# Faster start and finish of the fused LoRA-FFN and MoE kernel: fp32 products for the first weight pieces, new lot order, split final drain and store

A Trainium2 kernel in raw Bass, reviewed for correctness before it was run.

## The reference

~~~python
import numpy as np
import jax
import jax.numpy as jnp
def _softmax(x, axis=-1):
    return jax.nn.softmax(x, axis=axis)
def _gelu(x):
    return jax.nn.gelu(x, approximate=True)
def _silu(x):
    return jax.nn.silu(x)
def _sigmoid(x):
    return jax.nn.sigmoid(x)
def _layernorm(x, axis=-1, eps=1e-05):
    m = jnp.mean(x, axis=axis, keepdims=True)
    v = jnp.var(x, axis=axis, keepdims=True)
    return (x - m) / jnp.sqrt(v + eps)
def _scatter_add(tgt, idx, src, axis=0):
    return tgt.at[idx].add(src)
def _segment_sum(src, seg, n):
    return jax.ops.segment_sum(src, seg, n)
kernel_name = 'mk_adaln_ffn_d1_seqx_r4_67fd82'
def setup_inputs(seed: int=0):
    np.random.seed(seed)
    _w = jnp.asarray
    def _rec_inputs():
        import jax
        import jax.numpy as jnp
        _rk = jax.random.key(seed)
        x = -0.0003929 + 0.9999 * jax.random.normal(jax.random.fold_in(_rk, 1), (2, 1024, 256), jnp.float32)
        _lenS = 1024 - jax.random.randint(jax.random.fold_in(_rk, 7), (2,), 0, max(1, 1024 // 4) + 1, jnp.int32)
        _lenS2 = 1024 - jax.random.randint(jax.random.fold_in(_rk, 8), (2,), 0, max(1, 1024 // 4) + 1, jnp.int32)
        itok_B_0_7 = jax.random.randint(jax.random.fold_in(_rk, 11), (2,), 0, 8, jnp.int32)
        return (x, itok_B_0_7)
    x, itok_B_0_7 = _rec_inputs()
    def _L0_cond_setup():
        import jax, jax.numpy as jnp
        import numpy as np
        B, S, D, F = (32, 128, 256, 1024)
        R_COMMON, R_DOMAIN, E = (16, 16, 8)
        ALPHA = 2.0
        def _expert_lora(x, expert_ids, Wa, Wb):
            Ab = Wa[expert_ids]
            Bb = Wb[expert_ids]
            low = jnp.einsum('bsd,brd->bsr', x, Ab)
            return ALPHA * jnp.einsum('bsr,bor->bso', low, Bb)
        key = jax.random.key(seed)
        ks = jax.random.split(key, 12)
        sd = lambda k, shape: jax.random.normal(k, shape, dtype=jnp.float32) * (1.0 / np.sqrt(shape[-1]))
        return {'hidden_states': jax.random.normal(ks[0], (B, S, D), dtype=jnp.float32), 'expert_ids': jax.random.randint(ks[1], (B,), 0, E, dtype=jnp.int32), 'wi': sd(ks[2], (F, D)), 'wo': sd(ks[3], (D, F)), 'common_wi_a': sd(ks[4], (R_COMMON, D)), 'common_wi_b': sd(ks[5], (F, R_COMMON)), 'common_wo_a': sd(ks[6], (R_COMMON, F)), 'common_wo_b': sd(ks[7], (D, R_COMMON)), 'experts_wi_a': sd(ks[8], (E, R_DOMAIN, D)), 'experts_wi_b': sd(ks[9], (F, R_DOMAIN)) * jnp.ones((E, 1, 1)) * 0.0 + sd(ks[9], (E, F, R_DOMAIN)), 'experts_wo_a': sd(ks[10], (E, R_DOMAIN, F)), 'experts_wo_b': sd(ks[11], (E, D, R_DOMAIN))}
    _L0_cond_all = _L0_cond_setup()
    _L0_cond_in = {k: v for k, v in _L0_cond_all.items() if k in ('wi', 'wo', 'common_wi_a', 'common_wi_b', 'common_wo_a', 'common_wo_b', 'experts_wi_a', 'experts_wi_b', 'experts_wo_a', 'experts_wo_b')}
    del _L0_cond_all
    def _L0_ffn_setup():
        import jax, jax.numpy as jnp
        import numpy as np
        B, T, H = (8, 512, 256)
        F = 1024
        E = 8
        TOP_K = 2
        key = jax.random.key(seed)
        ks = jax.random.split(key, 6)
        s_h = 1.0 / np.sqrt(H)
        s_f = 1.0 / np.sqrt(F)
        return {'hidden_states': jax.random.normal(ks[0], (B, T, H), dtype=jnp.float32), 'gate_w': jax.random.uniform(ks[1], (H, E), minval=-s_h, maxval=s_h, dtype=jnp.float32), 'w1': jax.random.uniform(ks[2], (E, H, F), minval=-s_h, maxval=s_h, dtype=jnp.float32), 'b1': jax.random.uniform(ks[3], (E, F), minval=-s_h, maxval=s_h, dtype=jnp.float32), 'w2': jax.random.uniform(ks[4], (E, F, H), minval=-s_f, maxval=s_f, dtype=jnp.float32), 'b2': jax.random.uniform(ks[5], (E, H), minval=-s_f, maxval=s_f, dtype=jnp.float32)}
    _L0_ffn_all = _L0_ffn_setup()
    _L0_ffn_in = {k: v for k, v in _L0_ffn_all.items() if k in ('gate_w', 'w1', 'b1', 'w2', 'b2')}
    del _L0_ffn_all
    return {'x': x, 'itok_B_0_7': itok_B_0_7, 'L0_cond_wi': _L0_cond_in['wi'], 'L0_cond_wo': _L0_cond_in['wo'], 'L0_cond_common_wi_a': _L0_cond_in['common_wi_a'], 'L0_cond_common_wi_b': _L0_cond_in['common_wi_b'], 'L0_cond_common_wo_a': _L0_cond_in['common_wo_a'], 'L0_cond_common_wo_b': _L0_cond_in['common_wo_b'], 'L0_cond_experts_wi_a': _L0_cond_in['experts_wi_a'], 'L0_cond_experts_wi_b': _L0_cond_in['experts_wi_b'], 'L0_cond_experts_wo_a': _L0_cond_in['experts_wo_a'], 'L0_cond_experts_wo_b': _L0_cond_in['experts_wo_b'], 'L0_ffn_gate_w': _L0_ffn_in['gate_w'], 'L0_ffn_w1': _L0_ffn_in['w1'], 'L0_ffn_b1': _L0_ffn_in['b1'], 'L0_ffn_w2': _L0_ffn_in['w2'], 'L0_ffn_b2': _L0_ffn_in['b2']}
def reference(x, itok_B_0_7, L0_cond_wi, L0_cond_wo, L0_cond_common_wi_a, L0_cond_common_wi_b, L0_cond_common_wo_a, L0_cond_common_wo_b, L0_cond_experts_wi_a, L0_cond_experts_wi_b, L0_cond_experts_wo_a, L0_cond_experts_wo_b, L0_ffn_gate_w, L0_ffn_w1, L0_ffn_b1, L0_ffn_w2, L0_ffn_b2):
    import jax
    import jax.numpy as jnp
    def _L0_cond_ref(hidden_states, expert_ids, wi, wo, common_wi_a, common_wi_b, common_wo_a, common_wo_b, experts_wi_a, experts_wi_b, experts_wo_a, experts_wo_b):
        import jax, jax.numpy as jnp
        import numpy as np
        B, S, D, F = (32, 128, 256, 1024)
        R_COMMON, R_DOMAIN, E = (16, 16, 8)
        ALPHA = 2.0
        def _expert_lora(x, expert_ids, Wa, Wb):
            Ab = Wa[expert_ids]
            Bb = Wb[expert_ids]
            low = jnp.einsum('bsd,brd->bsr', x, Ab)
            return ALPHA * jnp.einsum('bsr,bor->bso', low, Bb)
        x = hidden_states
        hidden_i = jnp.einsum('bsd,fd->bsf', x, wi)
        hidden_i += ALPHA * jnp.einsum('bsr,fr->bsf', jnp.einsum('bsd,rd->bsr', x, common_wi_a), common_wi_b)
        hidden_i += _expert_lora(x, expert_ids, experts_wi_a, experts_wi_b)
        hidden_i = jax.nn.relu(hidden_i)
        hidden_o = jnp.einsum('bsf,df->bsd', hidden_i, wo)
        hidden_o += ALPHA * jnp.einsum('bsr,dr->bsd', jnp.einsum('bsf,rf->bsr', hidden_i, common_wo_a), common_wo_b)
        hidden_o += _expert_lora(hidden_i, expert_ids, experts_wo_a, experts_wo_b)
        return hidden_o
    def _L0_ffn_ref(hidden_states, gate_w, w1, b1, w2, b2):
        import jax, jax.numpy as jnp
        import numpy as np
        B, T, H = (8, 512, 256)
        F = 1024
        E = 8
        TOP_K = 2
        b, t, h = hidden_states.shape
        seq_rep = hidden_states.mean(axis=1)
        router_logits = seq_rep @ gate_w
        probs = jax.nn.softmax(router_logits.astype(jnp.float32), axis=-1)
        top_w, top_i = jax.lax.top_k(probs, TOP_K)
        top_w = top_w / top_w.sum(axis=-1, keepdims=True)
        top_w = top_w.astype(hidden_states.dtype)
        combine = jnp.zeros((b, E), dtype=hidden_states.dtype)
        combine = combine.at[jnp.arange(b)[:, None], top_i].set(top_w)
        out = jnp.zeros_like(hidden_states)
        for e in range(E):
            hmid = jax.nn.gelu(jnp.einsum('bth,hf->btf', hidden_states, w1[e]) + b1[e], approximate=False)
            y = jnp.einsum('btf,fh->bth', hmid, w2[e]) + b2[e]
            out = out + combine[:, e][:, None, None] * y
        return out
    x = x + _L0_ffn_ref(_L0_cond_ref(x, itok_B_0_7, L0_cond_wi, L0_cond_wo, L0_cond_common_wi_a, L0_cond_common_wi_b, L0_cond_common_wo_a, L0_cond_common_wo_b, L0_cond_experts_wi_a, L0_cond_experts_wi_b, L0_cond_experts_wo_a, L0_cond_experts_wo_b), L0_ffn_gate_w, L0_ffn_w1, L0_ffn_b1, L0_ffn_w2, L0_ffn_b2)
    return x
_drawn_inputs = setup_inputs
def setup_inputs(seed=0):
    import zlib
    import numpy as np
    out = dict(_drawn_inputs(seed))
    spreads = {}
    factors = {'L0_ffn_b1': 7.306, 'L0_ffn_b2': 6.188}
    for name, (base, spread) in spreads.items():
        noise = np.random.default_rng([zlib.crc32(name.encode()), seed]).standard_normal(out[name].shape)
        drawn = base * np.exp(spread * noise) if base else spread * noise
        out[name] = jnp.asarray(drawn.astype(out[name].dtype))
    for name, factor in factors.items():
        out[name] = (out[name] * factor).astype(out[name].dtype)
    return out
~~~

## The kernel before

This version passed the check below.

~~~python
from contextlib import ExitStack
import concourse.bass as bass
from concourse import mybir
F32 = mybir.dt.float32
F32R = mybir.dt.float32r
BF16 = mybir.dt.bfloat16
I32 = mybir.dt.int32
ALU = mybir.AluOpType
ACT = mybir.ActivationFunctionType
AX_X = mybir.AxisListType.X
P = 128
TOK = 512
LAG = 2
NH = LAG + 1
ALPHA = 2.0
TOP_K = 2
def build(nc, ids, xT, wiT, woT, lora, gate, w1, w2, b12, outT):
    D, NTOK = xT.shape
    F = wiT.shape[1]
    E = w1.shape[0]
    NB = ids.shape[1]
    KD = D // P
    FB = F // P
    CH = NTOK // NB // TOK
    NCH = NB * CH
    WCOL = 2 * KD * F
    DOWN = KD * F
    QCOL = WCOL // 4
    NQ = 4
    LR = lora.shape[1]
    G = LR // 3
    LCOL = lora.shape[2]
    assert QCOL == F and KD == 2 and FB == 8 and NB == 2 and CH == 2 and D == 2 * P
    N_COND = NCH * FB
    N_STEP = N_COND + NCH * TOP_K * FB
    def step_info(s):
        if s < N_COND:
            g, f = divmod(s, FB)
            return g, g, g // CH, 0, f, f == 0, f == FB - 1
        g, i = divmod(s - N_COND, TOP_K * FB)
        k, f = divmod(i, FB)
        return NCH + g, g, g // CH, k, f, i == 0, i == TOP_K * FB - 1
    def last_step(g):
        return FB * (g + 1) - 1 if g < NCH else N_COND + TOP_K * FB * (g - NCH + 1) - 1
    EXPERT_REGION = {(0, 0): 2, (0, 1): 0, (1, 0): 1, (1, 1): 2}
    REGION_FREE = {(0, 0): 0, (0, 1): last_step(CH - 1) + 1, (1, 0): N_COND,
                   (1, 1): last_step(NCH + CH - 1) - FB + 1}
    def region(s):
        _, _, b, k, _, _, _ = step_info(s)
        return b if s < N_COND else EXPERT_REGION[b, k]
    def up_piece(b, kd, f0, width):
        return b, kd * F + f0, width
    def down_piece(b, i):
        return b, DOWN + i * TOK, TOK
    Q, H = F // 4, F // 2
    PIECES = [up_piece(0, 0, 0, Q), up_piece(0, 1, 0, Q), up_piece(0, 0, Q, Q), up_piece(0, 1, Q, Q),
              down_piece(0, 0), up_piece(0, 0, H, H), up_piece(0, 1, H, H),
              down_piece(0, 1), down_piece(0, 2), down_piece(0, 3)]
    ROW0 = len(PIECES)
    PIECES += [up_piece(1, 0, 0, H), up_piece(1, 1, 0, H), up_piece(1, 0, H, H), up_piece(1, 1, H, H)]
    PIECES += [down_piece(1, i) for i in range(4)]
    SPARE = 2 * KD
    PIECE_BANK = [0, 1, 2, 3, SPARE, 2, 3, SPARE, 2, 3] + [SPARE] * (len(PIECES) - ROW0)
    def pieces_until(b, col, width):
        return max(n for n, (pb, at, w) in enumerate(PIECES) if pb == b and at < col + width and col < at + w) + 1
    def piece_before(n):
        return max((m for m in range(n) if PIECE_BANK[m] == PIECE_BANK[n]), default=None)
    UP_A, UP_B, DOWN_B, DOWN_A = 0, D, D + F, 2 * D + F
    LOTS = [[("A", UP_A, D), ("B", UP_B, Q)], [("B", UP_B + Q, H - Q)],
            [("B", DOWN_B, D), ("A", DOWN_A, Q)], [("B", UP_B + H, F - H)], [("A", DOWN_A + Q, F - Q)]]
    VECTOR_LOTS = (0, 1)
    def lot_cols(i):
        return slice(LOTS[i][0][1], LOTS[i][-1][1] + LOTS[i][-1][2])
    def lots_of(n):
        _, at, w = PIECES[n]
        if at < DOWN:
            a, b = (UP_A, D), (UP_B + at % F, w)
        else:
            a, b = (DOWN_A + (at - DOWN) // D * P, w // D * P), (DOWN_B, D)
        return [i for i, lot in enumerate(LOTS)
                if any(x < at + w and at < x + y for _, at, w in lot for x, y in (a, b))]
    X_AT = {2: 1, 12: 2, 18: 3}
    LORA_AT = {3: 0, 4: 1, 5: 2, 6: 3, 7: 4}
    PIECES_AT = {1: [5, 6], 2: [7], 3: [8], 4: [9]}
    PIECES_AT.update({s: [n] for s, n in zip((7, 8, 9, 10, 11, 13, 14, 15), range(ROW0, len(PIECES)))})
    EARLY_PRODUCTS = 5
    PRODUCTS_AT = {**PIECES_AT, 0: [5, 6], 1: []}
    ROUTE_AT = {last_step(CH - 1) + 4: 0, last_step(NCH - 1) + 4: 1}
    QUARTER_AT = dict(zip((23, 25, 27, 29, 31, 33, 35, 37,
                           40, 42, 44, 46, 58, 60, 62, 64), range(NB * TOP_K * NQ)))
    DRAIN_AT = {last_step(g) + LAG: g for g in range(2 * NCH - 1)}
    NSUM = 3
    WARM_UP, BRIDGE = 14, 4
    with ExitStack() as ctx:
        def sb(name, shape, dt=F32):
            return ctx.enter_context(nc.sbuf_tensor(name, shape, dt))
        def sem(name):
            return ctx.enter_context(nc.semaphore(name))
        hid_ps = ctx.enter_context(nc.psum_tensor("hid_ps", [P, NH, TOK], F32))
        out_ps = ctx.enter_context(nc.psum_tensor("out_ps", [P, 2 * KD, TOK], F32))
        spare_ps = ctx.enter_context(nc.psum_tensor("spare_ps", [P, TOK], F32))
        x_sb = sb("x_sb", [P, KD, NTOK])
        act_hi = sb("act_hi", [P, NCH, KD, TOK], F32R)
        act_lo = sb("act_lo", [P, NCH, KD, TOK], F32R)
        w_hi = sb("w_hi", [P, 3, WCOL], F32R)
        w_lo = sb("w_lo", [P, 3, WCOL], F32R)
        stage = sb("stage", [P, NQ, QCOL])
        stage_cols = stage[:, :, :].rearrange("p q c -> p (q c)")
        w_sum = sb("w_sum", [P, NSUM, TOK])
        lora_raw = sb("lora_raw", [LR, LCOL])
        lora_st = sb("lora_st", [LR, LCOL], F32R)
        hid = sb("hid", [P, 2, TOK])
        zeros = hid[:, 0, 0:TOK // 2].bitcast(BF16)
        hid_hi = sb("hid_hi", [P, NH, TOK], F32R)
        hid_lo = sb("hid_lo", [P, NH, TOK], F32R)
        gate_sb = sb("gate_sb", [P, KD, E])
        bias_sb = sb("bias_sb", [P, NB, TOP_K, FB + KD])
        tok_sum = sb("tok_sum", [P, NCH, KD])
        rank = sb("rank", [P, E])
        logit = sb("logit", [P, E])
        neg_max = sb("neg_max", [P, 1])
        expo = sb("expo", [P, E])
        exp_sum = sb("exp_sum", [P, 1])
        prob = sb("prob", [P, E])
        key = sb("key", [P, E])
        onehot = sb("onehot", [P, E])
        small = sb("small", [P, 8])
        mix = sb("mix", [P, NB, TOP_K])
        mixed_b2 = sb("mixed_b2", [P, NB, 2, KD])
        chosen = sb("chosen", [P, NB, TOP_K], I32)
        s_gate, s_out = sem("s_gate"), sem("s_out")
        s_x0 = [sem(f"s_x0{kd}") for kd in range(KD)]
        s_x = [None] + [sem(f"s_x{c}") for c in range(1, NCH)]
        s_wi = {f0: sem(f"s_wi{f0}") for f0 in (0, Q, H)}
        s_wo = [sem(f"s_wo{h}") for h in range(2)]
        s_lora = [[sem(f"s_lora{b}{i}") for i in range(len(LOTS))] for b in range(NB)]
        s_stage = [sem(f"s_stage{q}") for q in range(NQ)]
        s_bias = [[sem(f"s_bias{b}{k}") for k in range(TOP_K)] for b in range(NB)]
        s_up = sem("s_up")
        s_down = sem("s_down")
        s_prod = sem("s_prod")
        s_logit = sem("s_logit")
        s_hid = sem("s_hid")
        s_x0hi = sem("s_x0hi")
        s_xhi = sem("s_xhi")
        s_lhi = sem("s_lhi")
        s_whi = sem("s_whi")
        s_qhi = sem("s_qhi")
        s_chi = sem("s_chi")
        s_exp = sem("s_exp")
        s_hhi = sem("s_hhi")
        s_split = sem("s_split")
        s_wsum = sem("s_wsum")
        s_wlo = sem("s_wlo")
        s_qlo = sem("s_qlo")
        s_clo = sem("s_clo")
        s_route = sem("s_route")
        s_nmax = sem("s_nmax")
        s_pick = sem("s_pick")
        s_mix = sem("s_mix")
        s_b2 = sem("s_b2")
        s_fin = sem("s_fin")
        s_x0lo = sem("s_x0lo")
        s_xlo = sem("s_xlo")
        s_llo = [[sem(f"s_llo{b}{i}") for i in range(len(LOTS))] for b in range(NB)]
        s_zero = sem("s_zero")
        s_rank = sem("s_rank")
        def f32(ap):
            return ap.bitcast(F32)
        def chunk(c):
            return slice(c * TOK, (c + 1) * TOK)
        def piece_cols(n):
            return slice(PIECES[n][1], PIECES[n][1] + PIECES[n][2])
        def piece_bank(n):
            bank = spare_ps[:, :] if PIECE_BANK[n] == SPARE else out_ps[:, PIECE_BANK[n], :]
            return bank[:, 0:PIECES[n][2]]
        def lora_lo(eng, b, i):
            for side, at, width in LOTS[i]:
                rows = slice(G, 2 * G) if side == "A" else slice(2 * G, 3 * G)
                part = lora_st[rows, at:at + width]
                yield eng, s_llo[b][i], part, lora_raw[rows, at:at + width]
        block = ctx.enter_context(nc.Block())
        @block.sync
        def _(eng):
            def number(ap):
                return eng.value_load(ap, min_val=0, max_val=E - 1)
            def load_up(f0, f1):
                eng.dma_start(stage[:, 0:KD, f0:f1], wiT[:, f0:f1].rearrange("(k p) f -> p k f", p=P))\
                   .then_inc(s_wi[f0], 16)
            def load_down(h):
                eng.dma_start(stage[:, 2 + h, :].rearrange("p (f d) -> p f d", d=D),
                              woT[h * F // 2:(h + 1) * F // 2, :].rearrange("(f p) d -> p f d", p=P))\
                   .then_inc(s_wo[h], 16)
            def load_lora(b, i, e):
                cols = lot_cols(i)
                eng.dma_start(lora_raw[:, cols], lora[bass.ds(e, 1), :, cols].rearrange("e r c -> (e r) c"))\
                   .then_inc(s_lora[b][i], 16)
            load_up(0, Q)
            e = number(ids[0:1, 0:1])
            load_lora(0, 0, e)
            load_lora(0, 1, e)
            load_up(Q, H)
            load_lora(0, 2, e)
            load_down(0)
            load_lora(0, 3, e)
            load_up(H, F)
            load_lora(0, 4, e)
            load_down(1)
            for c in range(1, NCH):
                eng.dma_start(x_sb[:, :, chunk(c)], xT[:, chunk(c)].rearrange("(k p) t -> p k t", p=P))\
                   .then_inc(s_x[c], 16)
            eng.dma_start(gate_sb[:, :, :], gate.rearrange("(k p) e -> p k e", p=P)).then_inc(s_gate, 16)
            e = number(ids[0:1, 1:2])
            for i in range(len(LOTS)):
                eng.wait_ge(s_llo[0][i], len(LOTS[i]))
                load_lora(1, i, e)
            quarter = 0
            for b in range(NB):
                for k in range(TOP_K):
                    eng.wait_ge(s_pick, TOP_K * b + k + 1)
                    e_bk = number(chosen[0:1, b, k:k + 1])
                    eng.dma_start(bias_sb[:, b, k, :], b12[bass.ds(e_bk, 1), :, :].rearrange("e p c -> (e p) c"))\
                       .then_inc(s_bias[b][k], 16)
                    for q in range(NQ):
                        if quarter < NQ:
                            eng.wait_ge(s_wsum, len(PIECES))
                        else:
                            eng.wait_ge(s_qlo, quarter - NQ + 1)
                        if q < 2:
                            src = w1[bass.ds(e_bk, 1), q * P:(q + 1) * P, :].rearrange("e p f -> (e p) f")
                            dst = stage[:, q, :]
                        else:
                            rows = slice((q - 2) * F // 2, (q - 1) * F // 2)
                            src = w2[bass.ds(e_bk, 1), rows, :].rearrange("e (f p) d -> p (e f) d", p=P)
                            dst = stage[:, q, :].rearrange("p (f d) -> p f d", d=D)
                        eng.dma_start(dst, src).then_inc(s_stage[q], 16)
                        quarter += 1
            for c in range(NCH):
                for kd in range(KD):
                    eng.wait_ge(s_fin, KD * c + kd + 1)
                    eng.dma_start(outT[kd * P:(kd + 1) * P, chunk(c)], x_sb[:, kd, chunk(c)]).then_inc(s_out, 16)
            eng.wait_ge(s_out, 16 * NCH * KD)
        @block.gpsimd
        def _(eng):
            last = []
            def after_last(s, count):
                if last:
                    eng.wait_ge(*last[0])
                last[:] = [(s, count)]
            for e in range(E):
                after_last(s_rank, e + 1)
                eng.memset(rank[:, e:e + 1], float(E - e)).then_inc(s_rank, 1)
            def x_lo(c):
                after_last(s_xlo, c)
                eng.wait_ge(s_xhi, c)
                eng.tensor_tensor(act_lo[:, c, :, :], x_sb[:, :, chunk(c)], f32(act_hi[:, c, :, :]),
                                  ALU.subtract).then_inc(s_xlo, 1)
            def factors_lo(b, i):
                eng.wait_ge(s_lhi, len(LOTS) * b + i + 1)
                for n, (_, s, part, raw) in enumerate(lora_lo(eng, b, i)):
                    after_last(s, n + 1)
                    eng.tensor_tensor(part, raw, f32(part), ALU.subtract).then_inc(s, 1)
            for i in range(len(LOTS)):
                if i not in VECTOR_LOTS:
                    factors_lo(0, i)
            for s in range(N_COND):
                if s in LORA_AT:
                    factors_lo(1, LORA_AT[s])
                if s in X_AT:
                    x_lo(X_AT[s])
        @block.scalar
        def _(eng):
            def x0_hi(kd):
                eng.wait_ge(s_x0[kd], 16)
                eng.activation(act_hi[:, 0, kd, :], x_sb[:, kd, chunk(0)], ACT.Copy).then_inc(s_x0hi, 1)
            def x_hi(c):
                eng.wait_ge(s_x[c], 16)
                eng.activation(act_hi[:, c, :, :], x_sb[:, :, chunk(c)], ACT.Copy).then_inc(s_xhi, 1)
            def lora_hi(b, i):
                eng.wait_ge(s_lora[b][i], 16)
                if b:
                    eng.wait_ge(s_prod, max(n for n in range(ROW0) if i in lots_of(n)) + 1)
                eng.activation(lora_st[:, lot_cols(i)], lora_raw[:, lot_cols(i)], ACT.Copy).then_inc(s_lhi, 1)
            def piece_hi(n):
                eng.wait_ge(s_wsum, n + 1)
                b, _, width = PIECES[n]
                eng.activation(w_hi[:, b, piece_cols(n)], w_sum[:, n % NSUM, 0:width], ACT.Copy).then_inc(s_whi, 1)
            def hidden(s):
                g, c, b, k, f, _, _ = step_info(s)
                eng.wait_ge(s_up, s + 1)
                if s < N_COND:
                    if s >= NH:
                        eng.wait_ge(s_down, s - NH + 1)
                    eng.activation(hid_hi[:, s % NH, :], hid_ps[:, s % NH, :], ACT.Relu).then_inc(s_hid, 1)
                else:
                    eng.wait_ge(s_split, s - 1)
                    if f == 0:
                        eng.wait_ge(s_bias[b][k], 16)
                    eng.activation(hid[:, s % 2, :], hid_ps[:, s % NH, :], ACT.Gelu,
                                   bias=bias_sb[:, b, k, f:f + 1]).then_inc(s_hid, 1)
            def cond_out(g):
                eng.wait_ge(s_down, last_step(g) + 1)
                for kd in range(KD):
                    eng.activation(act_hi[:, g, kd, :], out_ps[:, KD * (g % 2) + kd, :], ACT.Copy,
                                   accum_out=tok_sum[:, g, kd:kd + 1]).then_inc(s_chi, 1)
            def router_exp(b):
                eng.wait_ge(s_nmax, b + 1)
                eng.activation(expo[:, :], logit[:, :], ACT.Exp, bias=neg_max[:, 0:1],
                               accum_out=exp_sum[:, 0:1]).then_inc(s_exp, 1)
            def quarter_hi(n):
                e, q = divmod(n, NQ)
                b, k = divmod(e, TOP_K)
                eng.wait_ge(s_stage[q], 16 * (e + 1))
                if q == 0:
                    eng.wait_ge(s_down, REGION_FREE[b, k])
                scale = 1.0
                if q >= 2:
                    eng.wait_ge(s_mix, TOP_K * b + k + 1)
                    scale = mix[:, b, k:k + 1]
                eng.activation(w_hi[:, EXPERT_REGION[b, k], q * QCOL:(q + 1) * QCOL], stage[:, q, :], ACT.Copy,
                               scale=scale).then_inc(s_qhi, 1)
            for kd in range(KD):
                eng.dma_start(x_sb[:, kd, chunk(0)], xT[kd * P:(kd + 1) * P, chunk(0)]).then_inc(s_x0[kd], 16)
            for kd in range(KD):
                x0_hi(kd)
            for i in range(3):
                lora_hi(0, i)
            for n in range(3):
                piece_hi(n)
            lora_hi(0, 3)
            piece_hi(3)
            for s in range(N_STEP):
                hidden(s)
                if s == 0:
                    piece_hi(4)
                    lora_hi(0, 4)
                for n in PIECES_AT.get(s, ()):
                    piece_hi(n)
                if s in X_AT:
                    x_hi(X_AT[s])
                if s in LORA_AT:
                    lora_hi(1, LORA_AT[s])
                if s in DRAIN_AT and DRAIN_AT[s] < NCH:
                    cond_out(DRAIN_AT[s])
                if s in ROUTE_AT:
                    router_exp(ROUTE_AT[s])
                if s in QUARTER_AT:
                    quarter_hi(QUARTER_AT[s])
        @block.tensor
        def _(eng):
            def three(out, w, a, start, stop):
                (w_h, w_l), (a_h, a_l) = w, a
                eng.matmul(out, w_h, a_h, start=start, stop=False)
                eng.matmul(out, w_h, a_l, start=False, stop=False)
                return eng.matmul(out, w_l, a_h, start=False, stop=stop)
            def lora_product(n):
                b, at, width = PIECES[n]
                out = piece_bank(n)
                for i in lots_of(n):
                    eng.wait_ge(s_llo[b][i], len(LOTS[i]))
                if piece_before(n) is not None:
                    eng.wait_ge(s_wsum, piece_before(n) + 1)
                if at < DOWN:
                    kd, f0 = divmod(at, F)
                    ins = eng.matmul(out, lora_st[:, UP_A + kd * P:UP_A + (kd + 1) * P],
                                     lora_st[:, UP_B + f0:UP_B + f0 + width], start=True, stop=True)
                else:
                    for j in range(width // D):
                        f = (at - DOWN) // D + j
                        ins = eng.matmul(out[:, j * D:(j + 1) * D], lora_st[:, DOWN_A + f * P:DOWN_A + (f + 1) * P],
                                         lora_st[:, DOWN_B:DOWN_B + D], start=True, stop=True)
                ins.then_inc(s_prod, 1)
            def up(s):
                g, c, b, k, f, first, _ = step_info(s)
                if s >= NH:
                    eng.wait_ge(s_split if s - NH < N_COND else s_hid, s - NH + 1)
                if s < N_COND:
                    if f == 0 and c:
                        eng.wait_ge(s_xlo, c)
                    if c % CH == 0:
                        eng.wait_ge(s_wlo, pieces_until(b, F + f * P, P))
                else:
                    if first:
                        eng.wait_ge(s_clo, KD * (c + 1))
                    if f == 0 and c % CH == 0:
                        eng.wait_ge(s_qlo, NQ * (TOP_K * b + k) + 2)
                r = region(s)
                for kd in range(KD):
                    if s == 0:
                        eng.wait_ge(s_x0lo, kd + 1)
                    cols = slice(kd * F + f * P, kd * F + (f + 1) * P)
                    ins = three(hid_ps[:, s % NH, :], (w_hi[:, r, cols], w_lo[:, r, cols]),
                                (act_hi[:, c, kd, :], act_lo[:, c, kd, :]), kd == 0, kd == KD - 1)
                ins.then_inc(s_up, 1)
            def down(s):
                g, c, b, k, f, first, last = step_info(s)
                eng.wait_ge(s_split, s + 1)
                if s < N_COND:
                    if c % CH == 0:
                        eng.wait_ge(s_wlo, pieces_until(b, DOWN + f * D, D))
                elif f % (FB // 2) == 0 and c % CH == 0:
                    eng.wait_ge(s_qlo, NQ * (TOP_K * b + k) + 3 + f // (FB // 2))
                r = region(s)
                for kd in range(KD):
                    bank = KD * (g % 2) + kd
                    if first:
                        if g < 2:
                            eng.wait_ge(s_wsum, max(n for n in range(ROW0) if PIECE_BANK[n] == bank) + 1)
                        elif g - 2 < NCH:
                            eng.wait_ge(s_clo, KD * (g - 2) + kd + 1)
                        else:
                            eng.wait_ge(s_fin, KD * (g - 2 - NCH) + kd + 1)
                    cols = slice(DOWN + f * D + kd * P, DOWN + f * D + (kd + 1) * P)
                    ins = three(out_ps[:, bank, :], (w_hi[:, r, cols], w_lo[:, r, cols]),
                                (hid_hi[:, s % NH, :], hid_lo[:, s % NH, :]), first, last)
                ins.then_inc(s_down, 1)
            def router_logits(b):
                if b == 0:
                    eng.wait_ge(s_gate, 16)
                eng.wait_ge(s_wsum, len(PIECES))
                eng.wait_ge(s_chi, KD * CH * (b + 1))
                if b:
                    eng.wait_ge(s_nmax, b)
                n = 0
                for c in range(CH * b, CH * (b + 1)):
                    for kd in range(KD):
                        ins = eng.matmul(spare_ps[:, 0:E], tok_sum[:, c, kd:kd + 1].to_broadcast([P, P]),
                                         gate_sb[:, kd, :], start=(n == 0), stop=(n == CH * KD - 1))
                        n += 1
                ins.then_inc(s_logit, 1)
            def warm_up(count):
                for _ in range(count):
                    eng.matmul(hid_ps[:, 0, :], zeros[:, 0:P], zeros, start=True, stop=True)
            eng.wait_ge(s_zero, 1)
            warm_up(WARM_UP)
            for n in range(EARLY_PRODUCTS):
                lora_product(n)
            warm_up(BRIDGE)
            for s in range(N_STEP + LAG):
                if s < N_STEP:
                    up(s)
                if s >= LAG:
                    down(s - LAG)
                for n in PRODUCTS_AT.get(s, ()):
                    lora_product(n)
                if s in ROUTE_AT:
                    router_logits(ROUTE_AT[s])
        @block.vector
        def _(eng):
            def factors_lo(b, i):
                eng.wait_ge(s_lhi, len(LOTS) * b + i + 1)
                for _, s, part, raw in lora_lo(eng, b, i):
                    eng.tensor_tensor(part, raw, f32(part), ALU.subtract).then_inc(s, 1)
            def x0_lo(kd):
                eng.wait_ge(s_x0hi, kd + 1)
                eng.tensor_tensor(act_lo[:, 0, kd, :], x_sb[:, kd, chunk(0)], f32(act_hi[:, 0, kd, :]),
                                  ALU.subtract).then_inc(s_x0lo, 1)
            def piece_sum(n):
                b, at, width = PIECES[n]
                if b == 0:
                    if at < DOWN:
                        eng.wait_ge(s_wi[at % F], 16)
                    else:
                        eng.wait_ge(s_wo[(at - DOWN) // QCOL], 16)
                eng.wait_ge(s_prod, n + 1)
                if n >= NSUM:
                    eng.wait_ge(s_wlo, n - NSUM + 1)
                eng.scalar_tensor_tensor(out=w_sum[:, n % NSUM, 0:width], in0=piece_bank(n), scalar=ALPHA,
                                         in1=stage_cols[:, piece_cols(n)], op0=ALU.mult, op1=ALU.add)\
                   .then_inc(s_wsum, 1)
            def piece_lo(n):
                b, _, width = PIECES[n]
                cols = piece_cols(n)
                eng.wait_ge(s_whi, n + 1)
                eng.tensor_tensor(w_lo[:, b, cols], w_sum[:, n % NSUM, 0:width], f32(w_hi[:, b, cols]),
                                  ALU.subtract).then_inc(s_wlo, 1)
            def make_pieces(lot):
                for n in lot:
                    piece_sum(n)
                for n in lot:
                    piece_lo(n)
            def split(s):
                eng.wait_ge(s_hid, s + 1)
                lo, hi = hid_lo[:, s % NH, :], hid_hi[:, s % NH, :]
                if s >= NH:
                    eng.wait_ge(s_down, s - NH + 1)
                if s < N_COND:
                    ins = eng.scalar_tensor_tensor(out=lo, in0=hid_ps[:, s % NH, :], scalar=0.0, in1=f32(hi),
                                                   op0=ALU.max, op1=ALU.subtract)
                else:
                    eng.tensor_copy(hi, hid[:, s % 2, :]).then_inc(s_hhi, 1)
                    eng.wait_ge(s_hhi, s - N_COND + 1)
                    ins = eng.tensor_tensor(lo, hid[:, s % 2, :], f32(hi), ALU.subtract)
                ins.then_inc(s_split, 1)
            def cond_lo(g):
                for kd in range(KD):
                    eng.wait_ge(s_chi, KD * g + kd + 1)
                    eng.tensor_tensor(act_lo[:, g, kd, :], out_ps[:, KD * (g % 2) + kd, :],
                                      f32(act_hi[:, g, kd, :]), ALU.subtract).then_inc(s_clo, 1)
            def result(g):
                c = g - NCH
                b = c // CH
                eng.wait_ge(s_down, last_step(g) + 1)
                for kd in range(KD):
                    eng.wait_ge(s_b2, 2 * (b + 1))
                    eng.scalar_tensor_tensor(out=x_sb[:, kd, chunk(c)], in0=out_ps[:, KD * (g % 2) + kd, :],
                                             scalar=mixed_b2[:, b, 1, kd:kd + 1], in1=x_sb[:, kd, chunk(c)],
                                             op0=ALU.add, op1=ALU.add).then_inc(s_fin, 1)
            def quarter_lo(n):
                e, q = divmod(n, NQ)
                b, k = divmod(e, TOP_K)
                cols = slice(q * QCOL, (q + 1) * QCOL)
                r = EXPERT_REGION[b, k]
                eng.wait_ge(s_qhi, n + 1)
                if q < 2:
                    ins = eng.tensor_tensor(w_lo[:, r, cols], stage[:, q, :], f32(w_hi[:, r, cols]), ALU.subtract)
                else:
                    ins = eng.scalar_tensor_tensor(out=w_lo[:, r, cols], in0=stage[:, q, :],
                                                   scalar=mix[:, b, k:k + 1], in1=f32(w_hi[:, r, cols]),
                                                   op0=ALU.mult, op1=ALU.subtract)
                ins.then_inc(s_qlo, 1)
            links = [0]
            def link(ins):
                links[0] += 1
                ins.then_inc(s_route, 1)
                eng.wait_ge(s_route, links[0])
            max1, key1, max2, key2, inv, pair, inv_pair = (small[:, i:i + 1] for i in range(7))
            def router_start(b):
                eng.wait_ge(s_logit, b + 1)
                if b:
                    eng.wait_ge(s_exp, b)
                link(eng.tensor_scalar(logit[:, :], spare_ps[:, 0:E], 1.0 / (CH * TOK), None, ALU.mult))
                link(eng.tensor_reduce(max1, logit[:, :], AX_X, ALU.max))
                eng.tensor_scalar(neg_max[:, :], max1, -1.0, None, ALU.mult).then_inc(s_nmax, 1)
            def router_softmax(b):
                eng.wait_ge(s_exp, b + 1)
                link(eng.reciprocal(inv, exp_sum[:, :]))
                link(eng.tensor_scalar(prob[:, :], expo[:, :], inv, None, ALU.mult))
            def pick(b, k, top, top_key):
                link(eng.tensor_reduce(top, prob[:, :], AX_X, ALU.max))
                link(eng.scalar_tensor_tensor(out=key[:, :], in0=prob[:, :], scalar=top, in1=rank[:, :],
                                              op0=ALU.is_equal, op1=ALU.mult))
                link(eng.tensor_reduce(top_key, key[:, :], AX_X, ALU.max))
                eng.tensor_scalar(chosen[:, b, k:k + 1], top_key, -1.0, float(E), ALU.mult, ALU.add)\
                   .then_inc(s_pick, 1)
            def router_pick_first(b):
                if b == 0:
                    eng.wait_ge(s_rank, E)
                pick(b, 0, max1, key1)
                link(eng.tensor_scalar(onehot[:, :], rank[:, :], key1, None, ALU.is_equal))
                link(eng.scalar_tensor_tensor(out=prob[:, :], in0=onehot[:, :], scalar=-2.0, in1=prob[:, :],
                                              op0=ALU.mult, op1=ALU.add))
            def router_pick_second(b):
                pick(b, 1, max2, key2)
            def router_mix(b):
                link(eng.tensor_tensor(pair, max1, max2, ALU.add))
                link(eng.reciprocal(inv_pair, pair))
                eng.tensor_tensor(mix[:, b, 0:1], max1, inv_pair, ALU.mult).then_inc(s_mix, 1)
                eng.tensor_tensor(mix[:, b, 1:2], max2, inv_pair, ALU.mult).then_inc(s_mix, 1)
            def mix_b2(b):
                eng.wait_ge(s_mix, TOP_K * (b + 1))
                for k in range(TOP_K):
                    eng.wait_ge(s_bias[b][k], 16)
                eng.tensor_scalar(mixed_b2[:, b, 0, :], bias_sb[:, b, 0, FB:FB + KD], mix[:, b, 0:1], None,
                                  ALU.mult).then_inc(s_b2, 1)
                eng.wait_ge(s_b2, 2 * b + 1)
                eng.scalar_tensor_tensor(out=mixed_b2[:, b, 1, :], in0=bias_sb[:, b, 1, FB:FB + KD],
                                         scalar=mix[:, b, 1:2], in1=mixed_b2[:, b, 0, :],
                                         op0=ALU.mult, op1=ALU.add).then_inc(s_b2, 1)
            eng.memset(zeros, 0.0).then_inc(s_zero, 1)
            for kd in range(KD):
                x0_lo(kd)
            for i in VECTOR_LOTS:
                factors_lo(0, i)
            for n in range(NSUM):
                piece_sum(n)
            piece_lo(0)
            piece_lo(1)
            piece_sum(3)
            piece_lo(2)
            piece_lo(3)
            make_pieces((4,))
            route_parts = (router_softmax, router_pick_first, router_pick_second, router_mix, mix_b2)
            for s in range(N_STEP):
                if s in ROUTE_AT:
                    router_start(ROUTE_AT[s])
                split(s)
                make_pieces(PIECES_AT.get(s, ()))
                if s in DRAIN_AT:
                    g = DRAIN_AT[s]
                    cond_lo(g) if g < NCH else result(g)
                for at, b in ROUTE_AT.items():
                    if s - at in (0, 1):
                        for part in (route_parts[:2], route_parts[2:4])[s - at]:
                            part(b)
                    if s - at == 5:
                        mix_b2(b)
                if s in QUARTER_AT:
                    quarter_lo(QUARTER_AT[s])
            result(2 * NCH - 1)
def kernel(**inputs):
    import numpy as np
    import concourse.bacc as bacc
    from concourse.bass_utils import run_bass_kernel_spmd
    a = {name: np.asarray(v) for name, v in inputs.items()}
    x = a["x"]
    NB, S, D = x.shape
    E, _, F = a["L0_ffn_w1"].shape
    def t(v):
        return np.swapaxes(v, -1, -2)
    def factors(common, own):
        rows = np.concatenate([np.broadcast_to(common, (E,) + common.shape), own], axis=1)
        return np.concatenate([rows] * 3, axis=1)
    lora = np.concatenate([
        factors(a["L0_cond_common_wi_a"], a["L0_cond_experts_wi_a"]),
        factors(t(a["L0_cond_common_wi_b"]), t(a["L0_cond_experts_wi_b"])),
        factors(t(a["L0_cond_common_wo_b"]), t(a["L0_cond_experts_wo_b"])),
        factors(a["L0_cond_common_wo_a"], a["L0_cond_experts_wo_a"]),
    ], axis=2)
    arrays = {
        "ids": a["itok_B_0_7"].reshape(1, NB),
        "xT": t(x.reshape(NB * S, D)),
        "wiT": t(a["L0_cond_wi"]),
        "woT": t(a["L0_cond_wo"]),
        "lora": lora,
        "gate": a["L0_ffn_gate_w"],
        "w1": a["L0_ffn_w1"],
        "w2": a["L0_ffn_w2"],
        "b12": np.concatenate([t(a["L0_ffn_b1"].reshape(E, F // P, P)), t(a["L0_ffn_b2"].reshape(E, D // P, P))],
                              axis=2),
    }
    nc = bacc.Bacc("TRN2", target_bir_lowering=False, num_devices=1)
    given, args = {}, []
    for name, v in arrays.items():
        v = np.ascontiguousarray(v)
        given[f"in_{name}"] = v
        args.append(nc.dram_tensor(f"in_{name}", v.shape, mybir.dt.from_np(v.dtype), kind="ExternalInput").ap())
    outT = nc.dram_tensor("outT", (D, NB * S), F32, kind="ExternalOutput").ap()
    build(nc, *args, outT)
    r = run_bass_kernel_spmd(nc, [given], core_ids=[0])
    return t(r.results[0]["outT"]).reshape(NB, S, D)
~~~

## The change

The change shortens the head and the tail of the kernel. The first four up-projection pieces take their LoRA product straight from the fp32 factors in `lora_raw`, so step 0 no longer waits for the hi/lo split of those factors. All factor splitting moves to GpSimd in a new lot order, and the two loads of the first x chunk go out on two queues. At the end, the last two down steps run one output block at a time, and the last chunk is finished and stored in four half blocks from two DMA queues.

~~~diff
--- before.py
+++ after.py
@@ -67,9 +67,11 @@
         return max((m for m in range(n) if PIECE_BANK[m] == PIECE_BANK[n]), default=None)
     UP_A, UP_B, DOWN_B, DOWN_A = 0, D, D + F, 2 * D + F
     LOTS = [[("A", UP_A, D), ("B", UP_B, Q)], [("B", UP_B + Q, H - Q)],
             [("B", DOWN_B, D), ("A", DOWN_A, Q)], [("B", UP_B + H, F - H)], [("A", DOWN_A + Q, F - Q)]]
-    VECTOR_LOTS = (0, 1)
+    RAW_PIECES = 4
+    LOT_ORDER = [(2, 0, 3, 4), (0, 1, 2, 3, 4)]
+    LOT_TURNS = [(b, i) for b in range(NB) for i in LOT_ORDER[b]]
     def lot_cols(i):
         return slice(LOTS[i][0][1], LOTS[i][-1][1] + LOTS[i][-1][2])
     def lots_of(n):
         _, at, w = PIECES[n]
@@ -79,19 +81,19 @@
             a, b = (DOWN_A + (at - DOWN) // D * P, w // D * P), (DOWN_B, D)
         return [i for i, lot in enumerate(LOTS)
                 if any(x < at + w and at < x + y for _, at, w in lot for x, y in (a, b))]
     X_AT = {2: 1, 12: 2, 18: 3}
-    LORA_AT = {3: 0, 4: 1, 5: 2, 6: 3, 7: 4}
+    LORA_AT = dict(zip((3, 4, 5, 6, 7), LOT_ORDER[1]))
     PIECES_AT = {1: [5, 6], 2: [7], 3: [8], 4: [9]}
     PIECES_AT.update({s: [n] for s, n in zip((7, 8, 9, 10, 11, 13, 14, 15), range(ROW0, len(PIECES)))})
-    EARLY_PRODUCTS = 5
-    PRODUCTS_AT = {**PIECES_AT, 0: [5, 6], 1: []}
+    EARLY_PRODUCTS = 4
+    PRODUCTS_AT = {**PIECES_AT, 0: [4], 1: [5, 6]}
     ROUTE_AT = {last_step(CH - 1) + 4: 0, last_step(NCH - 1) + 4: 1}
     QUARTER_AT = dict(zip((23, 25, 27, 29, 31, 33, 35, 37,
                            40, 42, 44, 46, 58, 60, 62, 64), range(NB * TOP_K * NQ)))
     DRAIN_AT = {last_step(g) + LAG: g for g in range(2 * NCH - 1)}
     NSUM = 3
-    WARM_UP, BRIDGE = 14, 4
+    WARM_UP = 9
     with ExitStack() as ctx:
         def sb(name, shape, dt=F32):
             return ctx.enter_context(nc.sbuf_tensor(name, shape, dt))
         def sem(name):
@@ -137,8 +139,9 @@
         s_stage = [sem(f"s_stage{q}") for q in range(NQ)]
         s_bias = [[sem(f"s_bias{b}{k}") for k in range(TOP_K)] for b in range(NB)]
         s_up = sem("s_up")
         s_down = sem("s_down")
+        s_last = sem("s_last")
         s_prod = sem("s_prod")
         s_logit = sem("s_logit")
         s_hid = sem("s_hid")
         s_x0hi = sem("s_x0hi")
@@ -159,8 +162,9 @@
         s_pick = sem("s_pick")
         s_mix = sem("s_mix")
         s_b2 = sem("s_b2")
         s_fin = sem("s_fin")
+        s_lastfin = sem("s_lastfin")
         s_x0lo = sem("s_x0lo")
         s_xlo = sem("s_xlo")
         s_llo = [[sem(f"s_llo{b}{i}") for i in range(len(LOTS))] for b in range(NB)]
         s_zero = sem("s_zero")
@@ -173,13 +177,17 @@
             return slice(PIECES[n][1], PIECES[n][1] + PIECES[n][2])
         def piece_bank(n):
             bank = spare_ps[:, :] if PIECE_BANK[n] == SPARE else out_ps[:, PIECE_BANK[n], :]
             return bank[:, 0:PIECES[n][2]]
-        def lora_lo(eng, b, i):
-            for side, at, width in LOTS[i]:
-                rows = slice(G, 2 * G) if side == "A" else slice(2 * G, 3 * G)
-                part = lora_st[rows, at:at + width]
-                yield eng, s_llo[b][i], part, lora_raw[rows, at:at + width]
+        def load_x0(eng, kd):
+            eng.dma_start(x_sb[:, kd, chunk(0)], xT[kd * P:(kd + 1) * P, chunk(0)]).then_inc(s_x0[kd], 16)
+        def last_half(n):
+            return n // 2, slice(n % 2 * TOK // 2, (n % 2 + 1) * TOK // 2)
+        def store_half(eng, n):
+            kd, half = last_half(n)
+            cols = slice((NCH - 1) * TOK + half.start, (NCH - 1) * TOK + half.stop)
+            eng.wait_ge(s_lastfin, n + 1)
+            eng.dma_start(outT[kd * P:(kd + 1) * P, cols], x_sb[:, kd, cols]).then_inc(s_out, 16)
         block = ctx.enter_context(nc.Block())
         @block.sync
         def _(eng):
             def number(ap):
@@ -197,8 +205,9 @@
                    .then_inc(s_lora[b][i], 16)
             load_up(0, Q)
             e = number(ids[0:1, 0:1])
             load_lora(0, 0, e)
+            load_x0(eng, 1)
             load_lora(0, 1, e)
             load_up(Q, H)
             load_lora(0, 2, e)
             load_down(0)
@@ -210,10 +219,13 @@
                 eng.dma_start(x_sb[:, :, chunk(c)], xT[:, chunk(c)].rearrange("(k p) t -> p k t", p=P))\
                    .then_inc(s_x[c], 16)
             eng.dma_start(gate_sb[:, :, :], gate.rearrange("(k p) e -> p k e", p=P)).then_inc(s_gate, 16)
             e = number(ids[0:1, 1:2])
-            for i in range(len(LOTS)):
-                eng.wait_ge(s_llo[0][i], len(LOTS[i]))
+            for i in LOT_ORDER[1]:
+                if i in LOT_ORDER[0]:
+                    eng.wait_ge(s_llo[0][i], len(LOTS[i]))
+                if i < 2:
+                    eng.wait_ge(s_prod, RAW_PIECES)
                 load_lora(1, i, e)
             quarter = 0
             for b in range(NB):
                 for k in range(TOP_K):
@@ -234,13 +246,15 @@
                             src = w2[bass.ds(e_bk, 1), rows, :].rearrange("e (f p) d -> p (e f) d", p=P)
                             dst = stage[:, q, :].rearrange("p (f d) -> p f d", d=D)
                         eng.dma_start(dst, src).then_inc(s_stage[q], 16)
                         quarter += 1
-            for c in range(NCH):
+            for c in range(NCH - 1):
                 for kd in range(KD):
                     eng.wait_ge(s_fin, KD * c + kd + 1)
                     eng.dma_start(outT[kd * P:(kd + 1) * P, chunk(c)], x_sb[:, kd, chunk(c)]).then_inc(s_out, 16)
-            eng.wait_ge(s_out, 16 * NCH * KD)
+            for n in range(0, 2 * KD, 2):
+                store_half(eng, n)
+            eng.wait_ge(s_out, 16 * ((NCH - 1) * KD + 2 * KD))
         @block.gpsimd
         def _(eng):
             last = []
             def after_last(s, count):
@@ -255,15 +269,17 @@
                 eng.wait_ge(s_xhi, c)
                 eng.tensor_tensor(act_lo[:, c, :, :], x_sb[:, :, chunk(c)], f32(act_hi[:, c, :, :]),
                                   ALU.subtract).then_inc(s_xlo, 1)
             def factors_lo(b, i):
-                eng.wait_ge(s_lhi, len(LOTS) * b + i + 1)
-                for n, (_, s, part, raw) in enumerate(lora_lo(eng, b, i)):
-                    after_last(s, n + 1)
-                    eng.tensor_tensor(part, raw, f32(part), ALU.subtract).then_inc(s, 1)
-            for i in range(len(LOTS)):
-                if i not in VECTOR_LOTS:
-                    factors_lo(0, i)
+                eng.wait_ge(s_lhi, LOT_TURNS.index((b, i)) + 1)
+                for n, (side, at, width) in enumerate(LOTS[i]):
+                    rows = slice(G, 2 * G) if side == "A" else slice(2 * G, 3 * G)
+                    part = lora_st[rows, at:at + width]
+                    after_last(s_llo[b][i], n + 1)
+                    eng.tensor_tensor(part, lora_raw[rows, at:at + width], f32(part), ALU.subtract)\
+                       .then_inc(s_llo[b][i], 1)
+            for i in LOT_ORDER[0]:
+                factors_lo(0, i)
             for s in range(N_COND):
                 if s in LORA_AT:
                     factors_lo(1, LORA_AT[s])
                 if s in X_AT:
@@ -318,23 +334,24 @@
                     eng.wait_ge(s_mix, TOP_K * b + k + 1)
                     scale = mix[:, b, k:k + 1]
                 eng.activation(w_hi[:, EXPERT_REGION[b, k], q * QCOL:(q + 1) * QCOL], stage[:, q, :], ACT.Copy,
                                scale=scale).then_inc(s_qhi, 1)
-            for kd in range(KD):
-                eng.dma_start(x_sb[:, kd, chunk(0)], xT[kd * P:(kd + 1) * P, chunk(0)]).then_inc(s_x0[kd], 16)
+            load_x0(eng, 0)
             for kd in range(KD):
                 x0_hi(kd)
-            for i in range(3):
-                lora_hi(0, i)
-            for n in range(3):
+            for n in range(2):
                 piece_hi(n)
-            lora_hi(0, 3)
-            piece_hi(3)
+            lora_hi(0, LOT_ORDER[0][0])
+            for n in range(2, 4):
+                piece_hi(n)
+            lora_hi(0, LOT_ORDER[0][1])
             for s in range(N_STEP):
                 hidden(s)
                 if s == 0:
+                    lora_hi(0, LOT_ORDER[0][2])
                     piece_hi(4)
-                    lora_hi(0, 4)
+                if s == 1:
+                    lora_hi(0, LOT_ORDER[0][3])
                 for n in PIECES_AT.get(s, ()):
                     piece_hi(n)
                 if s in X_AT:
                     x_hi(X_AT[s])
@@ -345,26 +362,34 @@
                 if s in ROUTE_AT:
                     router_exp(ROUTE_AT[s])
                 if s in QUARTER_AT:
                     quarter_hi(QUARTER_AT[s])
+            for n in range(1, 2 * KD, 2):
+                store_half(eng, n)
         @block.tensor
         def _(eng):
-            def three(out, w, a, start, stop):
+            def three(out, w, a, start, stop, wait_w_l=None):
                 (w_h, w_l), (a_h, a_l) = w, a
                 eng.matmul(out, w_h, a_h, start=start, stop=False)
                 eng.matmul(out, w_h, a_l, start=False, stop=False)
+                if wait_w_l:
+                    eng.wait_ge(*wait_w_l)
                 return eng.matmul(out, w_l, a_h, start=False, stop=stop)
             def lora_product(n):
                 b, at, width = PIECES[n]
                 out = piece_bank(n)
                 for i in lots_of(n):
-                    eng.wait_ge(s_llo[b][i], len(LOTS[i]))
+                    if n < RAW_PIECES:
+                        eng.wait_ge(s_lora[b][i], 16)
+                    else:
+                        eng.wait_ge(s_llo[b][i], len(LOTS[i]))
                 if piece_before(n) is not None:
                     eng.wait_ge(s_wsum, piece_before(n) + 1)
                 if at < DOWN:
                     kd, f0 = divmod(at, F)
-                    ins = eng.matmul(out, lora_st[:, UP_A + kd * P:UP_A + (kd + 1) * P],
-                                     lora_st[:, UP_B + f0:UP_B + f0 + width], start=True, stop=True)
+                    factors = lora_raw[0:G, :] if n < RAW_PIECES else lora_st[:, :]
+                    ins = eng.matmul(out, factors[:, UP_A + kd * P:UP_A + (kd + 1) * P],
+                                     factors[:, UP_B + f0:UP_B + f0 + width], start=True, stop=True)
                 else:
                     for j in range(width // D):
                         f = (at - DOWN) // D + j
                         ins = eng.matmul(out[:, j * D:(j + 1) * D], lora_st[:, DOWN_A + f * P:DOWN_A + (f + 1) * P],
@@ -376,9 +401,9 @@
                     eng.wait_ge(s_split if s - NH < N_COND else s_hid, s - NH + 1)
                 if s < N_COND:
                     if f == 0 and c:
                         eng.wait_ge(s_xlo, c)
-                    if c % CH == 0:
+                    if c % CH == 0 and s:
                         eng.wait_ge(s_wlo, pieces_until(b, F + f * P, P))
                 else:
                     if first:
                         eng.wait_ge(s_clo, KD * (c + 1))
@@ -387,22 +412,24 @@
                 r = region(s)
                 for kd in range(KD):
                     if s == 0:
                         eng.wait_ge(s_x0lo, kd + 1)
+                        eng.wait_ge(s_whi, kd + 1)
                     cols = slice(kd * F + f * P, kd * F + (f + 1) * P)
                     ins = three(hid_ps[:, s % NH, :], (w_hi[:, r, cols], w_lo[:, r, cols]),
-                                (act_hi[:, c, kd, :], act_lo[:, c, kd, :]), kd == 0, kd == KD - 1)
+                                (act_hi[:, c, kd, :], act_lo[:, c, kd, :]), kd == 0, kd == KD - 1,
+                                (s_wlo, kd + 1) if s == 0 else None)
                 ins.then_inc(s_up, 1)
-            def down(s):
+            def down(s, blocks=range(KD)):
                 g, c, b, k, f, first, last = step_info(s)
                 eng.wait_ge(s_split, s + 1)
                 if s < N_COND:
                     if c % CH == 0:
                         eng.wait_ge(s_wlo, pieces_until(b, DOWN + f * D, D))
                 elif f % (FB // 2) == 0 and c % CH == 0:
                     eng.wait_ge(s_qlo, NQ * (TOP_K * b + k) + 3 + f // (FB // 2))
                 r = region(s)
-                for kd in range(KD):
+                for kd in blocks:
                     bank = KD * (g % 2) + kd
                     if first:
                         if g < 2:
                             eng.wait_ge(s_wsum, max(n for n in range(ROW0) if PIECE_BANK[n] == bank) + 1)
@@ -412,9 +439,12 @@
                             eng.wait_ge(s_fin, KD * (g - 2 - NCH) + kd + 1)
                     cols = slice(DOWN + f * D + kd * P, DOWN + f * D + (kd + 1) * P)
                     ins = three(out_ps[:, bank, :], (w_hi[:, r, cols], w_lo[:, r, cols]),
                                 (hid_hi[:, s % NH, :], hid_lo[:, s % NH, :]), first, last)
-                ins.then_inc(s_down, 1)
+                if last and g == 2 * NCH - 1:
+                    ins.then_inc(s_last, 1)
+                elif kd == KD - 1:
+                    ins.then_inc(s_down, 1)
             def router_logits(b):
                 if b == 0:
                     eng.wait_ge(s_gate, 16)
                 eng.wait_ge(s_wsum, len(PIECES))
@@ -434,24 +464,21 @@
             eng.wait_ge(s_zero, 1)
             warm_up(WARM_UP)
             for n in range(EARLY_PRODUCTS):
                 lora_product(n)
-            warm_up(BRIDGE)
-            for s in range(N_STEP + LAG):
-                if s < N_STEP:
-                    up(s)
+            for s in range(N_STEP):
+                up(s)
                 if s >= LAG:
                     down(s - LAG)
                 for n in PRODUCTS_AT.get(s, ()):
                     lora_product(n)
                 if s in ROUTE_AT:
                     router_logits(ROUTE_AT[s])
+            for kd in range(KD):
+                for s in range(N_STEP - LAG, N_STEP):
+                    down(s, [kd])
         @block.vector
         def _(eng):
-            def factors_lo(b, i):
-                eng.wait_ge(s_lhi, len(LOTS) * b + i + 1)
-                for _, s, part, raw in lora_lo(eng, b, i):
-                    eng.tensor_tensor(part, raw, f32(part), ALU.subtract).then_inc(s, 1)
             def x0_lo(kd):
                 eng.wait_ge(s_x0hi, kd + 1)
                 eng.tensor_tensor(act_lo[:, 0, kd, :], x_sb[:, kd, chunk(0)], f32(act_hi[:, 0, kd, :]),
                                   ALU.subtract).then_inc(s_x0lo, 1)
@@ -567,16 +594,15 @@
                 eng.scalar_tensor_tensor(out=mixed_b2[:, b, 1, :], in0=bias_sb[:, b, 1, FB:FB + KD],
                                          scalar=mix[:, b, 1:2], in1=mixed_b2[:, b, 0, :],
                                          op0=ALU.mult, op1=ALU.add).then_inc(s_b2, 1)
             eng.memset(zeros, 0.0).then_inc(s_zero, 1)
-            for kd in range(KD):
-                x0_lo(kd)
-            for i in VECTOR_LOTS:
-                factors_lo(0, i)
-            for n in range(NSUM):
-                piece_sum(n)
+            x0_lo(0)
+            piece_sum(0)
+            piece_sum(1)
+            x0_lo(1)
             piece_lo(0)
             piece_lo(1)
+            piece_sum(2)
             piece_sum(3)
             piece_lo(2)
             piece_lo(3)
             make_pieces((4,))
@@ -596,9 +622,15 @@
                     if s - at == 5:
                         mix_b2(b)
                 if s in QUARTER_AT:
                     quarter_lo(QUARTER_AT[s])
-            result(2 * NCH - 1)
+            for n in range(2 * KD):
+                kd, half = last_half(n)
+                cols = slice((NCH - 1) * TOK + half.start, (NCH - 1) * TOK + half.stop)
+                eng.wait_ge(s_last, kd + 1)
+                eng.scalar_tensor_tensor(out=x_sb[:, kd, cols], in0=out_ps[:, KD * ((2 * NCH - 1) % 2) + kd, half],
+                                         scalar=mixed_b2[:, NB - 1, 1, kd:kd + 1], in1=x_sb[:, kd, cols],
+                                         op0=ALU.add, op1=ALU.add).then_inc(s_lastfin, 1)
 def kernel(**inputs):
     import numpy as np
     import concourse.bacc as bacc
     from concourse.bass_utils import run_bass_kernel_spmd
~~~

## The check

The check is the build for the chip, then a run in the instruction-level simulator with its race detector on. The run must end, and the outputs must be finite and agree with the reference within bounds. The ways it can end:

A. it passes
B. a data race: two accesses to the same memory (SBUF, PSUM or DRAM) that nothing orders, a PSUM bank conflict among them
C. a semaphore race: a wait that different increments can meet, or an increment or clear that is not ordered with a wait and can change what the wait sees
D. deadlock or hang: instructions wait on each other for ever, whether the build finds the cycle, the simulator stops, or the run times out
E. NaN or inf turns up in an output or on the way
F. wrong values: finite, but they differ from the reference by more than the check allows
G. a read of memory that was never written or still holds another tile's data, or an access out of bounds
H. the build refuses the kernel: no space, an operand or instruction that the hardware rules do not allow, or a check of the builder such as low-precision accumulation
I. the chip stops the program with an error

## The review, before the run

The riskiest places are those where an old ordering was removed: the reuse of `lora_raw`, the skipped lot, the step-0 waits, and the tail counts.

**`lora_raw` reuse.** PE now reads rows 0..31 for pieces 0..3, after `eng.wait_ge(s_lora[b][i], 16)`. `lots_of` gives lot 0 for pieces 0 and 1, and lots 0 and 1 for pieces 2 and 3. Batch 1 overwrites lots 0 and 1 only after `eng.wait_ge(s_prod, RAW_PIECES)`, so all four products are complete. Lots 0, 2, 3 and 4 also wait on `s_llo[0][i]`, which follows the GpSimd read and, through `s_lhi`, the ScalarE read.

**Lot 1 of batch 0 is never split.** It covers columns 512..768. Among batch-0 products that use `lora_st`, pieces 5 and 6 read 0..256 and 768..1280, while pieces 4 and 7..9 read 1280 upward. No unwritten byte is read. In batch 1, lot 1 is written before pieces 10 and 11, which wait on `s_llo[1][1]`.

**`s_lhi` order.** ScalarE issues (0,2), (0,0), (0,3), (0,4), then (1,0)..(1,4). That is exactly `LOT_TURNS`, and GpSimd follows the same sequence. Before overwriting `lora_st`, `lora_hi(1,0)` waits for `s_prod` 7 and `lora_hi(1,2)` for 10, so the old readers have finished.

**Start-up cycle hunt.**
- PE runs products 0..3 with four distinct banks and no predecessor, then `up(0)`, product 4, `up(1)`, products 5 and 6.
- VectorE's `piece_sum(4)` needs `s_prod` 5, which comes after `up(0)`. That step needs `s_x0lo` 2, `s_whi` 2 and `s_wlo` 2, all produced earlier in the VectorE and ScalarE streams.
- Product 4 needs lot 2, split before the step loop. Product 5 needs lot 3, whose `lora_hi` precedes `piece_hi(4)`. Product 7 needs lot 4, issued at step 1.
- No engine waits on something behind itself.

**Step 0.** `three` issues both `w_h` matmuls after `s_whi >= kd+1` and the `w_l` matmul after `s_wlo >= kd+1`. Pieces 0 and 1 are kd 0 and kd 1, so the counts name the right data. `up(1)` still waits for `s_wlo` 2.

**`w_sum` ring.** `piece_sum(3)` reuses slot 0 after `s_wlo` 1, and `piece_sum(4)` reuses slot 1 after `s_wlo` 2. These waits are unchanged, and VectorE program order satisfies them.

**Tail.**
- The main loop reaches `down(93)`. The tail then runs 94 and 95 for kd 0, then 94 and 95 for kd 1.
- `s_down` ends at 95: `down(94,[0])` adds nothing and `down(94,[1])` adds one. The largest remaining wait is 93, in `split(95)`; `REGION_FREE` and the drains wait for less.
- `s_last` goes to 1 after bank 2 is finished and to 2 after bank 3. VectorE reads bank 2 while PE writes bank 3. The Trainium skill's page "PSUM — Partial Sum Buffer" says different banks run clean.
- Per bank, the accumulation order and start flags are unchanged.

**Final result and stores.** `s_fin` ends at 6, which matches the sync loop over three chunks. `mixed_b2` needs no new wait, because `result(6)` already waited for `s_b2` 4 on the same engine. The halves are columns 0..256 and 256..512 of chunk 3. Each store waits for `s_lastfin >= n+1`. `s_out` receives 6 + 4 DMAs of 16, and the one wait is for 160, so only all ten increments together can meet it, even from two queues.

**Operands.** The raw matmul is fp32 on both sides, with K=32, M=128, N=256. The router already uses fp32 matmuls. Rows 0..31 hold the full common and expert factors, since the host repeats them three times. The result is the full product, at least as accurate as the three-term split.

**SBUF, PSUM and semaphores.** The tile set is unchanged and still uses eight banks. Two semaphores are added, for about 70 in total.

The place deserving least trust is the `lora_raw` hand-over to batch 1 for lots 0 and 1, since a second class of reader was added there. The `s_prod` wait closes it.

A 91%, B 3%, C 1%, D 2%, E 0.5%, F 1%, G 0.5%, H 1%, I 0%.
Forecast: A.

## The result

The version passed the check.

## Why

The run settles only that this version builds, ends, raises no race and agrees with the reference. No run with a line left out is shown, so every slip below is reasoned from the code and not run.

**`lora_raw` handed to batch 1.** PE reads it for pieces 0 to 3 after `eng.wait_ge(s_lora[b][i], 16)`. Sync reloads lots 0 and 1 after `eng.wait_ge(s_prod, RAW_PIECES)`.

A second chain gives the same order. ScalarE runs `lora_hi(0, LOT_ORDER[0][1])`, which is lot 0, after `piece_hi(3)`. That piece waits for `s_wsum` 4, which VectorE raises only after `s_prod` 4. Sync waits for `s_llo[0][0]` before it loads lot 0, and it loads lot 1 after that. The new `s_prod` wait is therefore a direct guard on an order that other lines already imply.

**The skipped lot.** Lot 1 of batch 0 is never split, and only pieces 2 and 3 use its columns 512 to 767. Both are below `RAW_PIECES`. With `RAW_PIECES` at 2, piece 2 would wait for `s_llo[0][1]`, which nothing raises. Without the guard `if i in LOT_ORDER[0]:`, sync would wait for that same semaphore for ever.

**`s_lhi` turns.** ScalarE issues lots 2, 0, 3, 4 of batch 0 and then 0 to 4 of batch 1. `LOT_TURNS.index((b, i)) + 1` names those counts.

The old formula would ask for count 5 at lot 4 of batch 0. In ScalarE's code order, `piece_hi(7)` at step 2 stands before the fifth `lora_hi` at step 3. GpSimd would wait for that fifth increment. ScalarE would wait in `piece_hi(7)` for product 7, which needs `s_llo[0][4]` from GpSimd. That is a deadlock.

**Start-up order.** Products 0 to 3 need no splitting, and product 4 needs lot 2, split before the loop. Lot 3's `lora_hi` comes after `hidden(0)`, which waits for `up(0)`. Product 5 needs lot 3 and is placed at step 1, after `up(0)`. Placed before `up(0)`, it would deadlock.

**Step 0.** The block wait on `s_wlo` is skipped by `if c % CH == 0 and s:`. Two finer waits replace it: `eng.wait_ge(s_whi, kd + 1)` before both `w_h` matmuls, and `(s_wlo, kd + 1) if s == 0 else None` before the `w_l` one. Pieces 0 and 1 are kd 0 and kd 1, so the counts name the right data. Dropping either wait would leave a read of `w_hi` or `w_lo` unordered with its writer.

**Tail.** The main loop ends with `down(93)`, leaving `s_down` at 94. `down(94, [0])` raises nothing and `down(94, [1])` raises it to 95. The remaining waits, 92 and 93 in the last two splits, are already met.

`s_last` is 1 when bank 2 is complete and 2 when bank 3 is. VectorE waits `kd + 1`, so it reads bank 2 while PE writes bank 3. A wait of 1 for both would let it read bank 3 during accumulation.

**Stores.** Three chunks give six DMAs and the halves give four. The sum is 160, exactly what `eng.wait_ge(s_out, 16 * ((NCH - 1) * KD + 2 * KD))` asks. The old total of 128 could be met before two stores had landed.

**Numerics.** `lora_raw[0:G, :]` holds the 32 real rows. Their fp32 product replaces the sum of three products of split factors. The run shows the kernel's outputs within bounds; it does not compare this product by itself.

The evidence does not settle the numerical margin, the time gained, or which of the overlapping waits could be removed.

## On a chip

The pass leaves open how the fp32 product of the raw factors, the float32r splits and ScalarE's table functions round on the chip, and with what margin; nothing shown measures that for this kernel. Reading bank 2 while PE writes bank 3 rests on the page the review named, which reports different banks as clean.

## The review in hindsight

The forecast was right. What decided it was counting each moved wait against its producers: the `lots_of` table for the skipped lot, the order of `s_lhi` increments against `LOT_TURNS`, `s_down` ending at 95, and `s_out` reaching 160. The start-up hunt also placed products 4, 5 and 7 against the lots they wait for.

One omission can be named, though the statement it concerns was right. The review gives least trust to the `lora_raw` hand-over and writes "The `s_prod` wait closes it." It did not follow the other chain, from `s_llo[0][0]` back through `piece_hi(3)` to `s_prod` 4, which already orders both lots. The place had a second support that the review did not name.

The line "No engine waits on something behind itself" is correct, but it is a summary. The review gives the main dependencies of that hunt without going on through the later steps.

## What to carry to other kernels

When a stage is skipped for some items, list every wait on that stage's semaphore and check that each has an increment or a guard, and that something else still orders any access whose wait a guard removes; here the skipped lot needed both `RAW_PIECES` and `if i in LOT_ORDER[0]:`. When the order of work changes, derive the wait counts from the order itself, as `LOT_TURNS` does. When several DMAs in flight together share one semaphore, wait for their full total: the Trainium skill's page "DMA: Bandwidth & Descriptors" says that intermediate values do not tell which bytes have landed.
